# A change to a kernel

A Trainium2 kernel in raw Bass. Each change is traced through the code before it is run; then its result is given, and at the end why.

## The inputs

From the reference program:

~~~python
kernel_name = 'mk_gps_d1_gnn_r8_e88e23'
~~~

The reference program's inputs, by name, type and shape:

~~~text
x: float32 [6250, 256]
src: int32 [100000]
dst: int32 [100000]
L0_gnn_W1: float32 [256, 256]
L0_gnn_att_src1: float32 [4, 64]
L0_gnn_att_dst1: float32 [4, 64]
L0_gnn_b1: float32 [256]
L0_gnn_W2: float32 [256, 256]
L0_gnn_att_src2: float32 [4, 64]
L0_gnn_att_dst2: float32 [4, 64]
L0_gnn_b2: float32 [256]
L0_mix_Wqkv: float32 [1536, 256]
L0_mix_Wout: float32 [256, 512]
L0_mix_bout: float32 [256]
L0_ffn_gate_w: float32 [256, 16]
L0_ffn_gate_b: float32 [16]
L0_ffn_w1: float32 [16, 256, 512]
L0_ffn_b1: float32 [16, 512]
L0_ffn_w2: float32 [16, 512, 256]
L0_ffn_b2: float32 [16, 256]
L0_ffn_gamma: float32 [256]
L0_ffn_beta: float32 [256]
~~~

## The kernel

This version passes the check below. Parts that the changes do not touch are left out, as marked.

~~~python
from contextlib import ExitStack
import numpy as np
import concourse.bass as bass
from concourse import mybir
F32 = mybir.dt.float32
BF16 = mybir.dt.bfloat16
I32 = mybir.dt.int32
U32 = mybir.dt.uint32
ALU = mybir.AluOpType
ACT = mybir.ActivationFunctionType
AX = mybir.AxisListType
ds = bass.ds
P = 128
N = 6250
E = 100000
C = 256
H = 4
CH = C // H
NT = (N + P - 1) // P
# ... lines 20 to 26 left out
GW = C + H
# ... lines 28 to 36 left out
NX = 16
# ... lines 38 to 44 left out
class Chain:
    def __init__(self, eng, sem):
        self.eng, self.sem, self.base, self.n = eng, sem, 0, 0
# ... lines 48 to 51 left out
    def hold(self, ins, tick):
        self.n += 1
        ins.then_inc(self.sem, 1)
        hold(self.eng, self.sem, self.base + self.n, tick)
# ... lines 56 to 77 left out
BUFS = 4
# ... lines 79 to 81 left out
    skewed(eng, NT, BUFS, BUFS, 1, [(o, told(step)) for o, step in stages])
def uses(q, n=NT):
    return len(range(q, n, BUFS))
def later(i, n):
    return not isinstance(i, int) or i >= n
def build(nc, a, out):
# ... lines 88 to 94 left out
    xf_d = scratch("xf_d", ((NT + 1) * P, GW))
    moe_d = scratch("moe_d", ((NT + 1) * P, C))
    spare_d = scratch("spare_d", (2, P, P))
    weights_in = nc.alloc_semaphore(name="weights_in")
    with ExitStack() as top:
        def sb(name, shape, dt=F32, ctx=top):
            return ctx.enter_context(nc.sbuf_tensor(name, shape, dt))
        def stage(program, *args):
            own = []
            def sem(name):
                own.append(nc.alloc_semaphore(name=name))
                return own[-1]
            program(nc, *args, sem)
            nc.clear_and_free_semaphores(own)
            nc.all_engine_barrier()
        ident = sb("ident", [P, P])
        ones = sb("ones", [P, P])
        eps = sb("eps", [P, 1])
# ... lines 113 to 118 left out
        w1 = sb("w1", [P, NX, 2, FF])
        acc = sb("acc", [P, NT + 3, GW])
        extra = acc[:, NT, 0:4 * (NT + 1)].rearrange("p (t c) -> p t c", c=4)
        with ExitStack() as gnn:
            identb = sb("identb", [P, P], BF16, gnn)
            iota = sb("iota", [P, P], BF16, gnn)
            mixM = sb("mixM", [P, 2, C], F32, gnn)
# ... lines 126 to 147 left out
            stage(prepare_edges, a, srcp, ident, identb, ones, iota, eps, code, lower, upper, first_tile, passes)
            spare = w1[:, 14:16].rearrange("p e k f -> p (e k f)")
            ahead = w1[:, 12:16].rearrange("p e k f -> p (e k f)")
            hidden = (a, table[1], ident, dtab, wext1, spare)
            combine = (a, xnT_d, xf_d, moe_d, ident, ones, eps, mixM, hot, extra, w1, weights_in, ahead)
            stage(project_inputs, a, xnT_d, table[0], ident, eps, acc, dtab, dotsT, wkvT, wq, woutT, wext1)
            stage(bounds, 0, ident, ones, acc, dtab, own, peak, parts, wide)
            stage(maxima, 0, srcp, table[0], ident, identb, iota, own, peak, parts, wide, windows)
            stage(gat_edges, 0, srcp, table[0], *edges, attention, hidden)
            stage(bounds, 1, ident, ones, acc, dtab, own, peak, parts, wide)
            stage(maxima, 1, srcp, table[1], ident, identb, iota, own, peak, parts, wide, windows)
            stage(gat_edges, 1, srcp, table[1], *edges, None, combine)
        with ExitStack() as ffn:
            w2 = sb("w2", [P, NX, FF // P, C], F32, ffn)
# ... lines 162 to 168 stand in the diff
        def sb(name, shape, dt=F32):
            return ctx.enter_context(nc.sbuf_tensor(name, shape, dt))
        iota_i = sb("iota_i", [P, P], I32)
# ... lines 172 to 181 left out
        rows = sb("rows", [1, 2 * P])
# ... lines 183 to 192 left out
        ps = ctx.enter_context(nc.psum_tensor("pe_ps", [P, 512], F32))
        ps2 = ctx.enter_context(nc.psum_tensor("pe_ps2", [P, 512], F32))
        s = {n: sem("e_" + n) for n in ("filled", "loaded", "stored", "consts", "steps", "turned", "rowed", "spread", "tiled", "zeroed")}
        block = ctx.enter_context(nc.Block())
# ... lines 197 to 199 left out
        def _(sp):
            sp.dma_start(srcp[0:E].rearrange("(p f) -> p f", p=P // 4), a["src"].rearrange("(p f) -> p f", p=P // 4)).then_inc(s["stored"], 16)
            sp.wait_ge(s["filled"], 3)
            sp.dma_start(srcp[E:NC * CE].rearrange("(p t) -> p t", t=KT), zero_i[0:P - REST, :]).then_inc(s["stored"], 16)
            sp.dma_start(dst_i[:, 0:FULL * KT].rearrange("p (k t) -> p k t", t=KT), whole).then_inc(s["loaded"], 16)
            sp.dma_start(dst_i[0:REST, FULL * KT:NC * KT], part).then_inc(s["loaded"], 16)
            sp.dma_start(by_chunk_i[0:FULL, :], a["dst"][0:FULL * CE].rearrange("(k e) -> k e", e=CE)).then_inc(s["loaded"], 16)
            sp.dma_start(by_chunk_i[FULL:NC, 0:REST * KT], a["dst"][FULL * CE:E].rearrange("(k e) -> k e", k=1)).then_inc(s["loaded"], 16)
            sp.wait_ge(s["stored"], 32)
        @block.gpsimd
        def _(pool):
            pool.memset(ones[:], 1.0)
            pool.memset(eps[:], EPS)
            pool.memset(ident[:], 0.0).then_inc(s["zeroed"], 1)
            pool.iota(iota_i[:], pattern=[[1, P]], base=0, channel_multiplier=0)
            pool.iota(partition_i[:], pattern=[[0, 1]], base=0, channel_multiplier=1)
            pool.wait_ge(s["zeroed"], 1)
            pool.affine_select(out=ident[:], in_=ident[:], compare_op=ALU.not_equal, fill=1.0, base=0,
                               pattern=[[-1, P]], channel_multiplier=1).then_inc(s["consts"], 1)
        @block.vector
        def _(dve):
# ... lines 221 to 228 left out
            dve.wait_ge(s["loaded"], 64)
# ... lines 230 to 238 left out
            dve.wait_ge(s["turned"], 1)
# ... lines 240 to 271 left out
        def _(pe):
            pe.wait_ge(s["consts"], 1)
            pe.wait_ge(s["tiled"], 1)
            pe.transpose(ps[0:1, 0:P], ends[:, 0:1], ident[:])
            pe.transpose(ps[0:1, P:2 * P], ends[:, 1:2], ident[:]).then_inc(s["turned"], 1)
            pe.wait_ge(s["rowed"], 1)
            pe.matmul(ps2[:, 0:2 * NC], ones[0:1, :], spread_row[:].rearrange("o a k -> o (a k)"), start=True, stop=True).then_inc(s["spread"], 1)
def project_inputs(nc, a, xnT_d, table, ident, eps, acc, dtab, dotsT, wkvT, wq, woutT, wext1, sem):
    with ExitStack() as ctx:
        def sb(name, shape, dt=F32):
            return ctx.enter_context(nc.sbuf_tensor(name, shape, dt))
        def pb(name, shape):
            return ctx.enter_context(nc.psum_tensor(name, shape, F32))
# ... lines 285 to 293 left out
        mv = sb("mv", [P, 2, 2])
        rs = sb("rs", [P, 2, 2])
# ... lines 296 to 300 left out
        loaded, steps, turned, moved = sem("i_loaded"), sem("i_steps"), sem("i_turned"), sem("i_moved")
        first_block = ExitStack()
        block = first_block.enter_context(nc.Block())
        @block.sync
        def _(sp):
            sp.dma_start(wext[:, :, 0:C], a["L0_gnn_W1"].rearrange("(k p) n -> p k n", p=P)).then_inc(loaded, 16)
            sp.dma_start(att[:, 0, :], a["L0_gnn_att_src1"].rearrange("(o h) c -> o (h c)", o=1).to_broadcast([P, C])).then_inc(loaded, 16)
            sp.dma_start(att[:, 1, :], a["L0_gnn_att_dst1"].rearrange("(o h) c -> o (h c)", o=1).to_broadcast([P, C])).then_inc(loaded, 16)
            sp.dma_start(wext1[:, :, 0:C], a["L0_gnn_W2"].rearrange("(k p) n -> p k n", p=P)).then_inc(loaded, 16)
            sp.dma_start(att1[:, 0, :], a["L0_gnn_att_src2"].rearrange("(o h) c -> o (h c)", o=1).to_broadcast([P, C])).then_inc(loaded, 16)
            sp.dma_start(att1[:, 1, :], a["L0_gnn_att_dst2"].rearrange("(o h) c -> o (h c)", o=1).to_broadcast([P, C])).then_inc(loaded, 16)
            sp.dma_start(wkv[:], a["L0_mix_Wqkv"][MI:3 * MI, :].rearrange("(k p) c -> p k c", p=P)).then_inc(loaded, 16)
            sp.dma_start(wq, a["L0_mix_Wqkv"][0:MI, :].rearrange("(k p) c -> p k c", p=P)).then_inc(loaded, 16)
            sp.dma_start(wout[:], a["L0_mix_Wout"].rearrange("(k p) c -> p k c", p=P)).then_inc(loaded, 16)
# ... lines 315 to 338 left out
        def _(pe):
            pe.wait_ge(loaded, 144)
            for g in range(6):
                if g:
                    pe.wait_ge(moved, g)
                for j in range(4):
                    if g < 4:
                        kc, q = g // 2, g % 2
                        ins = pe.transpose(psW[:, j * P:(j + 1) * P], wkv[:, 4 * q + j, kc * P:(kc + 1) * P], ident[:])
                    else:
                        ins = pe.transpose(psW[:, j * P:(j + 1) * P], wout[:, g - 4, j * P:(j + 1) * P], ident[:])
                ins.then_inc(turned, 1)
# ... lines 351 to 355 left out
        def _(sp):
            def load(i, q):
                r = rows_of(i)
                if later(i, BUFS):
                    sp.wait_ge(s["xn"], i - BUFS + 1)
                sp.dma_start(x[0:r, q, :], a["x"][ds(i * P, r), :]).then_inc(s[f"x_in{q}"], 16)
            tiles(sp, (0, load))
        @block2.gpsimd
        def _(pool):
            def store_h(i, q):
                pool.wait_ge(s["h_out"], i * 2 + 2)
                pool.dma_start(table[ds(i * P, P), :], acc[:, ds(i, 1), :].rearrange("p o f -> p (o f)")).then_inc(s["h_stored"], 16)
            tiles(pool, (0, store_h))
            pool.wait_ge(s["h_stored"], 16 * NT)
        @block2.vector
        def _(dve):
            first, norm = Chain(dve, s["first"]), Chain(dve, s["norm"])
            def stats(i, q):
# ... lines 374 to 377 left out
            def normalise(i, q):
# ... lines 379 to 386 left out
        def _(act):
            def project(i, q):
# ... lines 389 to 391 left out
            def root(i, q):
                act.wait_ge(s["stats"], i + 1)
                act.activation(rs[:, q % 2, 0:1], mv[:, q % 2, 1:2], ACT.Sqrt, bias=eps[:, 0:1]).then_inc(s["root"], 1)
            def turned(i, q):
# ... lines 396 to 406 left out
        def _(pe):
            def project(i, q):
# ... lines 409 to 414 left out
            def turn(i, q):
# ... lines 416 to 433 left out
def bounds(nc, layer, ident, ones, acc, dtab, own, peak, parts, wide, sem):
    with ExitStack() as ctx:
        def sb(name, shape, dt=F32):
            return ctx.enter_context(nc.sbuf_tensor(f"{name}_{layer}", shape, dt))
# ... lines 438 to 445 left out
        ps = ctx.enter_context(nc.psum_tensor(f"bd_ps{layer}", [P, 512], F32))
        s = {n: sem(f"bd{layer}_{n}") for n in ("steps", "ends", "turned", "diagonal", "spread")}
        block = ctx.enter_context(nc.Block())
# ... lines 449 to 473 left out
        def _(pe):
            pe.wait_ge(s["ends"], 1)
            pe.transpose(ps[0:2 * H, 0:P], ends[:], ident[:]).then_inc(s["turned"], 1)
            pe.wait_ge(s["diagonal"], 1)
            pe.matmul(ps[:, 256:256 + 2 * H], ones[0:2 * H, :], diag[:], start=True, stop=True).then_inc(s["spread"], 1)
# ... lines 479 to 481 left out
def maxima(nc, layer, srcp, table, ident, identb, iota, own, peak, parts, wide, windows, sem):
    with ExitStack() as ctx:
        def sb(name, shape, dt=F32):
            return ctx.enter_context(nc.sbuf_tensor(f"{name}_{layer}", shape, dt))
        def pb(name, shape, dt=F32):
            return ctx.enter_context(nc.psum_tensor(f"{name}_{layer}", shape, dt))
# ... lines 488 to 509 left out
        block = ctx.enter_context(nc.Block())
        def passes_over(eng, begin, step, end=None):
            rounds = eng.value_load(passes[0:1, 0:1], min_val=1, max_val=NT + 1)
# ... lines 513 to 521 left out
        def _(sp):
            def step(g, c):
                sp.wait_ge(s["read"], g + 1)
                sp.dma_start(idx[:], srcp[ds(c * CE, CE)].rearrange("(p t) -> p t", t=KT)).then_inc(s["idx_in"], 16)
            with far(sp):
                passes_over(sp, lambda r: None, step)
        @block.gpsimd
        def _(pool):
            def step(g, c):
                hold(pool, s["idx_in"], g * 16 + 16, s["tick"])
                for k in range(KT):
                    pool.indirect_dma_start(out=G[:, k, :], out_offset=None, in_=table,
                                            in_offset=bass.IndirectOffsetOnAxis(ap=idx[:, k:k + 1], axis=0)).then_inc(s["g_in"], 16)
            with far(pool):
                passes_over(pool, lambda r: None, step)
# ... lines 537 to 585 left out
        def _(act):
            def step(g, c):
                act.wait_ge(s["turned"], g + 1)
                act.activation(hotT[:], psT[:], ACT.Copy).then_inc(s["hotT"], 1)
            with far(act):
                passes_over(act, lambda r: None, step)
# ... lines 592 to 610 left out
def gat_edges(nc, layer, srcp, table, identb, iota, acc, own, peak, parts, windows, attention, last, sem):
    with ExitStack() as ctx:
        def sb(name, shape, dt=F32):
            return ctx.enter_context(nc.sbuf_tensor(f"{name}_{layer}", shape, dt))
        def pb(name, shape, dt=F32):
            return ctx.enter_context(nc.psum_tensor(f"{name}_{layer}", shape, dt))
# ... lines 617 to 633 left out
        if attention:
            xnT_d, eps, wkvT, wq, woutT, zmix, sq, ks, vs, xnT, dotsT, mixM = attention
            a, table_out, ident, dtab, wext, scratch = last
# ... lines 637 to 644 left out
            bias = scratch[:, 2 * C:2 * C + 2]
        else:
            a, xnT_d, xf_d, moe_d, ident, ones, eps, mixM, pair_hot, extra, w1, weights_in, scratch = last
# ... lines 648 to 658 left out
            hidden, xf, xfT, beta, gate = part(C), part(C), part(C), part(C), part(2 * NX).rearrange("p (k e) -> p k e", k=2)
            bias = part(2 * C)
            gbias = part(NX)
            logits = part(NT * NX).rearrange("p (t e) -> p t e", e=NX)
            st, mv, rs = part(6), part(2), part(3)
# ... lines 664 to 679 left out
        s = {n: sem(f"g{layer}_{n}") for n in names}
        block = ctx.enter_context(nc.Block())
        assert NC == 2 * NT
        PER_STORE = 16 if attention else 32
        def chunks(eng, begin, end, *stages):
            rounds = eng.value_load(passes[0:1, 0:1], min_val=1, max_val=NT + 1)
# ... lines 686 to 698 left out
        def nothing(r):
            pass
        def new_pass(eng):
            return lambda r: hold(eng, s["pass"], r * 2 + 2, s["tick"])
        def new_dest(eng):
            return lambda r: hold(eng, s["dests"], r + 1, s["tick"])
        def both_new(eng):
            def begin(r):
                new_pass(eng)(r)
                new_dest(eng)(r)
            return begin
        def dest_of(eng, i):
            return eng.value_load(dest[0:1, ds(i, 1)], min_val=0, max_val=NT + 2)
        @block.sync
        def _(sp):
            def load(g, c, q, par, use):
                sp.wait_ge(s["logits"], g + 1)
                sp.dma_start(idx[:, q, :], srcp[ds(c * CE, CE)].rearrange("(p t) -> p t", t=KT)).then_inc(s[f"idx_in{q}"], 16)
            sp.sem_inc(s["stored"], PER_STORE)
            if attention:
                for kc in range(2):
                    sp.dma_start(bias[:, kc:kc + 1], a["L0_gnn_b1"][kc * P:(kc + 1) * P].rearrange("(p o) -> p o", o=1)).then_inc(s["constants"], 16)
                def load_x(t, i, b, use):
# ... lines 722 to 732 stand in the diff
                sp.dma_start(beta, a["L0_ffn_beta"].rearrange("(o c) -> o c", o=1).to_broadcast([P, C])).then_inc(s["constants"], 16)
                sp.dma_start(gate, a["L0_ffn_gate_w"].rearrange("(k p) e -> p k e", p=P)).then_inc(s["constants"], 16)
                sp.dma_start(gbias, a["L0_ffn_gate_b"].rearrange("(o e) -> o e", o=1).to_broadcast([P, NX])).then_inc(s["constants"], 16)
                def load_x(t, i, b, use):
                    n = rows_of(i)
# ... lines 738 to 748 stand in the diff
            hold(sp, s["stored"], rounds * (PER_STORE * NT) + PER_STORE, s["tick"])
        @block.gpsimd
        def _(pool):
            steps = Chain(pool, s["dest_steps"])
            def dests():
                pool.tensor_scalar(dest[:], iota[0:1, 0:NT], behind[:, 0:1], float(NT + 2), ALU.add, ALU.min).then_inc(s["dests"], 1)
            def gather(g, c, q, par, use):
                pool.wait_ge(s[f"idx_in{q}"], 16 * use + 16)
                hold(pool, s["added"], g + 1, s["tick"])
# ... lines 758 to 760 left out
            def next_dests(r):
                hold(pool, s["stored"], r * (PER_STORE * NT) + PER_STORE * (NT + 1), s["tick"])
                pool.tensor_scalar(behind[:], behind[:], -SPREAD, None, ALU.add).then_inc(s["dest_steps"], 1)
                hold(pool, s["dest_steps"], r + 2, s["tick"])
# ... lines 765 to 771 left out
        def _(dve):
            dve.sem_inc(s["logits"], SLOTS)
            dve.sem_inc(s["target_read"], 1)
            dve.sem_inc(s["acc"], 4)
            dve.tensor_copy(code_r[:], code[:]).then_inc(s["pass"], 1)
            dve.tensor_copy(window_tile[:], first_tile[:]).then_inc(s["pass"], 1)
            dve.tensor_tensor(own[:], own[:], peak[:], ALU.subtract).then_inc(s["own"], 1)
# ... lines 779 to 788 left out
            def one_hot(g, c, q, par, use):
                for k in range(KT):
                    dve.tensor_scalar(hot[:, q, k, :], iota[:], code_r[:, ds(c * KT + k, 1)], None, ALU.is_equal).then_inc(s["hot"], 1)
# ... lines 792 to 798 stand in the diff
                dve.wait_ge(s["target_read"], g + 2)
                dve.wait_ge(s[f"g_in{q}"], 16 * KT * use + 16 * KT)
# ... lines 801 to 806 stand in the diff
                dve.tensor_tensor(f, f, w, ALU.mult).then_inc(s["scaled"], 1)
            def gain(g, c, q, par, use):
                first = dve.value_load(window_tile[0:1, ds(c, 1)], min_val=0, max_val=NT)
                dve.wait_ge(s["added"], g + 1 + SLOTS)
                for half_of, mask in enumerate((lower, upper)):
                    dve.wait_ge(s["acc"], g * 2 + 4)
                    into = acc[:, ds(first + half_of, 1), :].rearrange("p o f -> p (o f)")
                    dve.scalar_tensor_tensor(into, psA[:, par, 0:GW], mask[:, ds(c, 1)], into, ALU.mult, ALU.add).then_inc(s["acc"], 1)
            def denominators(t, i, b, use):
# ... lines 816 to 818 left out
                hold(dve, s["acc"], t * 4 + (8 if isinstance(i, int) and i == NT - 1 else 10), s["tick"])
                d = dest_of(dve, i)
                dve.reciprocal(rden[:], acc[:, ds(d, 1), C:GW].rearrange("p o h -> p (o h)")).then_inc(s["rden"], 1)
            def next_pass(r):
# ... lines 823 to 829 left out
            if attention:
                def sums(t, i, b, use):
                    dve.wait_ge(s["squared"], t + 1)
                    dve.tensor_reduce(ss[:, 0, :], sq.rearrange("p a (g d) -> p (a g) d", d=MD), AX.X, ALU.add).then_inc(s["kvsum"], 1)
                def keys(t, i, b, use):
                    key.at(t * 2)
                    dve.wait_ge(s["kvroot"], t + 1)
                    key.link(dve.reciprocal(ss[:, 2, :], ss[:, 1, :]))
                    key.link(dve.tensor_tensor(rkv[:], ss[:, 2, 0:MH], ss[:, 2, MH:2 * MH], ALU.mult))
                    dve.wait_ge(s["dots"], t + SLOTS)
                    dve.tensor_tensor(ks.rearrange("p (g d) -> p g d", d=MD), psKV[:, 0, :].rearrange("p (g d) -> p g d", d=MD),
                                      rkv[:].rearrange("p (g d) -> p g d", d=1).to_broadcast([P, MH, MD]), ALU.mult).then_inc(s["ks"], 1)
# ... lines 842 to 848 stand in the diff
                        dve.tensor_scalar(dotsT[h * MD:(h + 1) * MD, hp, h * MD:(h + 1) * MD], psM[h * MD:(h + 1) * MD, hp * P + h * MD:hp * P + (h + 1) * MD],
                                          1.0 / N, None, ALU.mult).then_inc(s["end"], 1)
# ... lines 851 to 853 left out
                dve.tensor_copy(mixM[:].rearrange("p k f -> p (k f)"), psM[:, 0:2 * C])
            else:
                steps = Chain(dve, s["end"])
                def stats(t, i, b, use):
                    hold(dve, s["mixed"], t + 1 + SLOTS, s["tick"])
                    dve.bn_stats(st, psY[:, 0:C]).then_inc(s["halves"], 1)
                    hold(dve, s["halves"], t + 1, s["tick"])
                    dve.bn_aggr(mv, st).then_inc(s["moments"], 1)
                def with_beta(t, i, b, use):
                    d = dest_of(dve, i)
                    dve.wait_ge(s["yb"], t + 1)
                    dve.tensor_tensor(acc[:, ds(d, 1), 0:C].rearrange("p o f -> p (o f)"), psY[:, 0:C], beta, ALU.add).then_inc(s["yb"], 1)
                def scales(t, i, b, use):
                    dve.wait_ge(s["root"], t + 1)
                    dve.reciprocal(rs[:, 1:2], rs[:, 0:1]).then_inc(s["inverse"], 1)
                    dve.wait_ge(s["inverse"], t + 1)
                    dve.scalar_tensor_tensor(rs[:, 2:3], mv[:, 0:1], -1.0, rs[:, 1:2], ALU.mult, ALU.mult).then_inc(s["scale"], 1)
                dve.wait_ge(s["number"], 1)
                steps.link(dve.tensor_copy(number[:], number_i[:]))
# ... lines 873 to 879 stand in the diff
                for k in range(2):
                    l = masked if k else logits
# ... lines 882 to 889 left out
                dve.tensor_tensor(gap[:], top[:, :, 1], top[:, :, 0], ALU.subtract).then_inc(s["gap"], 1)
                dve.wait_ge(s["exp"], 1)
                steps.link(dve.tensor_scalar(one[:], gap[:], 1.0, None, ALU.add))
                steps.link(dve.reciprocal(one[:], one[:]))
# ... lines 894 to 899 left out
        def _(act):
# ... lines 901 to 904 left out
            def floats(g, c, q, par, use):
                act.wait_ge(s["hot"], g * KT + KT)
                act.wait_ge(s["added"], g + 1)
                act.activation(hotf[:, q, :, :], hot[:, q, :, :], ACT.Copy).then_inc(s["hotf"], 1)
            def turned(g, c, q, par, use):
                act.wait_ge(s["turned"], g + 1)
                act.activation(hotT[:, q, :, :], psT[:], ACT.Copy).then_inc(s["hotT"], 1)
            def exps(g, c, q, par, use):
# ... lines 913 to 915 left out
            def divide(t, i, b, use):
# ... lines 917 to 924 left out
            if attention:
                def squares(t, i, b, use):
# ... lines 927 to 930 left out
                    act.wait_ge(s["dots"], t + 1)
                    act.activation(vs[b], psKV[:, 1, :], ACT.Copy).then_inc(s["vs"], 1)
                def roots(t, i, b, use):
                    act.wait_ge(s["kvsum"], t + 2)
                    act.activation(ss[:, 1, :], ss[:, 0, :], ACT.Sqrt, bias=eps[:, 0:1], scale=1.0 / MD).then_inc(s["kvroot"], 1)
                def relu(t, i, b, use):
                    act.wait_ge(s["fin_turned"], t + 2)
                    act.wait_ge(s["projected"], t + 1)
                    for kc in range(2):
                        ins = act.activation(hidT[:, kc, :], psF[:, kc * P:(kc + 1) * P], ACT.Relu, bias=bias[:, kc:kc + 1])
                    ins.then_inc(s["relu"], 1)
                def copies(t, i, b, use):
                    d = dest_of(act, i)
                    act.wait_ge(s["projected"], t + 2)
                    act.wait_ge(s["stored"], t * 16 + 16)
# ... lines 946 to 955 stand in the diff
                def root(t, i, b, use):
                    act.wait_ge(s["moments"], t + 1)
                    act.activation(rs[:, 0:1], mv[:, 1:2], ACT.Sqrt, bias=eps[:, 0:1]).then_inc(s["root"], 1)
                def normalise(t, i, b, use):
                    act.wait_ge(s["scale"], t + 1)
                    act.wait_ge(s["fin_turned"], t + 1)
                    act.wait_ge(s["stored"], t * 32 + 32)
                    act.activation(xf, psY[:, 0:C], ACT.Identity, bias=rs[:, 2:3], scale=rs[:, 1:2]).then_inc(s["xf"], 1)
                def xf_turned(t, i, b, use):
                    act.wait_ge(s["fin_turned"], t + 2)
                    act.wait_ge(s["gated"], t + 1)
                    act.activation(xfT, psX[:, 0:2 * P], ACT.Copy).then_inc(s["xfT"], 1)
# ... lines 968 to 977 stand in the diff
        def _(pe):
            pe.sem_inc(s["added"], SLOTS)
            pe.sem_inc(s["fin_turned"], 1)
            def targets(g, c, q, par, use):
# ... lines 982 to 984 left out
                if attention and later(c, 1):
                    pe.wait_ge(s["scaled"], g)
                for k in range(KT):
                    ins = pe.matmul(psD[:, 2 * k:2 * k + 2, :, :].rearrange("p g c h -> p (g c h)"), hotT[:, q, k, :], dwin[:, q, :], start=True, stop=True)
                ins.then_inc(s["targets"], 1)
            def turn(g, c, q, par, use):
# ... lines 991 to 994 left out
                ins.then_inc(s["turned"], 1)
            def add(g, c, q, par, use):
                pe.wait_ge(s["hotf"], g + 1)
                pe.wait_ge(s["scaled"], g + 1)
# ... lines 999 to 1002 left out
            if attention:
                def values(t, i, b, use):
# ... lines 1005 to 1009 left out
                def keys(t, i, b, use):
# ... lines 1011 to 1014 left out
                def dots(t, i, b, use):
# ... lines 1016 to 1018 left out
                    for hp in range(4):
                        ins = pe.matmul(psM[:, hp * P:(hp + 1) * P], vs[b][0:r, hp * P:(hp + 1) * P], ks[0:r, hp * P:(hp + 1) * P],
                                        start=(not later(i, 1) and hp == 0), stop=(r == LAST), skip_group_check=True)
                    ins.then_inc(s["dots"], 1)
                def fin_turn(t, i, b, use):
                    pe.wait_ge(s["hidden"], t + 2)
                    pe.wait_ge(s["out"], t * 2 + 4)
                    for kc in range(2):
                        ins = pe.transpose(psF[:, kc * P:(kc + 1) * P], hidden[:, kc * P:(kc + 1) * P], ident[:])
                    ins.then_inc(s["fin_turned"], 1)
                def project(t, i, b, use):
                    pe.wait_ge(s["relu"], t + 1)
                    for kc in range(2):
                        ins = pe.matmul(psF[:, 0:HW], hidT[:, kc, :], wext[:, kc, :], start=(kc == 0), stop=(kc == 1))
                    ins.then_inc(s["projected"], 1)
                pe.sem_inc(s["dots"], SLOTS)
# ... lines 1035 to 1041 stand in the diff
                ins.then_inc(s["end"], 1)
                pe.wait_ge(s["end"], 10)
                for kc in range(2):
# ... lines 1045 to 1047 left out
            else:
                def mix(t, i, b, use):
                    pe.wait_ge(s[f"x_in{b}"], 32 * use + 32)
                    pe.wait_ge(s["hidden"], t + 2)
                    pe.wait_ge(s["xf"], t + 1)
                    for kc in range(2):
                        pe.matmul(psY[:, 0:C], xnT[b][:, kc * P:(kc + 1) * P], mixM[:, kc, :], start=(kc == 0), stop=False)
                    pe.matmul(psY[:, 0:C], ident[:], x[b], start=False, stop=False)
                    pe.matmul(psY[:, 0:C], ones[0:1, :], bias[0:1, 0:C], start=False, stop=False)
                    pe.matmul(psY[:, 0:C], ident[:], hidden, start=False, stop=True).then_inc(s["mixed"], 1)
                def fin_turn(t, i, b, use):
                    pe.wait_ge(s["xf"], t + 2)
                    pe.wait_ge(s["xfT"], t + 1)
                    for kc in range(2):
                        ins = pe.transpose(psX[:, kc * P:(kc + 1) * P], xf[:, kc * P:(kc + 1) * P], ident[:])
                    ins.then_inc(s["fin_turned"], 1)
                def gates(t, i, b, use):
                    pe.wait_ge(s["xfT"], t + 2)
                    pe.wait_ge(s["gate_logits"], t + 1)
                    for kc in range(2):
                        ins = pe.matmul(psG[:, 0:NX], xfT[:, kc * P:(kc + 1) * P], gate[:, kc, :], start=(kc == 0), stop=(kc == 1))
                    ins.then_inc(s["gated"], 1)
                pe.sem_inc(s["mixed"], SLOTS)
# ... lines 1071 to 1077 stand in the diff
            return ctx.enter_context(nc.sbuf_tensor(name, shape, dt))
        GROUP = 3
        groups = [range(g, min(g + GROUP, NT)) for g in range(0, NT, GROUP)]
        rest = w1e[:].rearrange("p a k f -> p (a k f)")[:, NT * 2 * NX:]
        b1, across, before, number = rest[0:NX * FF // P, 0:P], rest[:, P:2 * P], rest[:, 2 * P:3 * P], rest[:, 3 * P:3 * P + NT]
# ... lines 1083 to 1085 left out
        total, carry = (work[:, o:o + size].rearrange("p (e t) -> p e t", t=NT) for o in (size, 2 * size))
# ... lines 1087 to 1108 left out
        ps = [ctx.enter_context(nc.psum_tensor(f"ops{n}", [P, 512], F32)) for n in range(4)]
# ... lines 1110 to 1112 left out
        s = {n: sem("o_" + n) for n in ("consts", "steps", "both", "ranked", "pads", "slots", "places", "tokens", "listed", "b1", "b1T", "extra",
                                        "upto", "column", "past", "owner")}
        block = ctx.enter_context(nc.Block())
# ... lines 1116 to 1118 left out
        def _(sp):
            sp.dma_start(xf_d.rearrange("(t p) c -> p t c", p=P)[:, :, C:GW], extra).then_inc(s["extra"], 16)
            sp.wait_ge(s["extra"], 16)
        @block.scalar
        def _(act):
            act.dma_start(b1, a["L0_ffn_b1"].rearrange("e (k p) -> (e k) p", p=P)).then_inc(s["b1"], 16)
            act.dma_start(w1[:, NX - 4:NX, :, :], a["L0_ffn_w1"][NX - 4:NX].rearrange("e (k p) f -> p e k f", p=P)).then_inc(weights_in, 16)
            for e in range(0, NX, 4):
                act.dma_start(w2[:, e:e + 4, :, :], a["L0_ffn_w2"][e:e + 4].rearrange("e (k p) f -> p e k f", p=P)).then_inc(weights_in, 16)
            act.wait_ge(s["b1T"], 1)
            act.activation(b1T[:].rearrange("p e k -> p (e k)"), psB[:, 0:NX * FF // P], ACT.Copy)
            for g, group in enumerate(groups):
                act.wait_ge(s["places"], g + 1)
                for m, i in enumerate(group):
                    pair = places[:, g % 2, 2 * m:2 * m + 2, :]
                    act.activation(pair, pair, ACT.Copy, scale=number[:, i:i + 1]).then_inc(s["tokens"], 1)
        @block.gpsimd
        def _(pool):
            pool.memset(before, 1.0).then_inc(s["pads"], 1)
            pool.iota(across_i[:], pattern=[[1, P]], base=0, channel_multiplier=0).then_inc(s["consts"], 1)
            pool.iota(number_i[:], pattern=[[P, NT]], base=1, channel_multiplier=1).then_inc(s["consts"], 1)
            pool.wait_ge(s["pads"], 1)
            pool.affine_select(out=before, in_=before, compare_op=ALU.is_gt, fill=0.0, base=0,
                               pattern=[[1, P]], channel_multiplier=-1).then_inc(s["consts"], 1)
# ... lines 1143 to 1234 left out
def experts(nc, a, xf_d, moe_d, spare_d, ident, expert, expert_f, token, landed, w1, w1e, w2, b1T, acc, weights_in, sem):
    with ExitStack() as ctx:
        def sb(name, shape, dt=F32):
            return ctx.enter_context(nc.sbuf_tensor(name, shape, dt))
        def pb(name):
            return ctx.enter_context(nc.psum_tensor(name, [P, 2, 512], F32))
# ... lines 1241 to 1244 left out
        scaled = sb("xscaled", [P, 2, C])
# ... lines 1246 to 1251 left out
        block = ctx.enter_context(nc.Block())
# ... lines 1253 to 1259 left out
        def _(sp):
            def bias(j, q):
                e = expert_of(sp, j)
                if later(j, 2):
                    sp.wait_ge(s["o"], j - 1)
                sp.dma_start(b2[:, q % 2, :], a["L0_ffn_b2"][ds(e, 1), :].to_broadcast([P, C])).then_inc(s[f"b2_{q % 2}"], 16)
            pairs(sp, (0, bias))
        @block.scalar
        def _(act):
            def turned(j, q):
                act.wait_ge(s["turned"], j + 1)
                if later(j, 2):
                    act.wait_ge(s["hid_ps"], j - 1)
                act.activation(xT[:, q % 2, :, :].rearrange("p k f -> p (k f)"), psX[:, q % 2, 0:2 * P], ACT.Copy).then_inc(s["xT"], 1)
            def weights(j, q):
# ... lines 1275 to 1277 left out
                act.activation(w1e[:, q % 2, :, :].rearrange("p k f -> p (k f)"), w1[:, ds(e, 1), :, :].rearrange("p o k f -> p (o k f)"), ACT.Copy).then_inc(s["w1e"], 1)
            def scale(j, q):
                act.wait_ge(s["o"], j + 1)
                if later(j, 2):
                    act.wait_ge(s[f"summed{q % 2}"], (j - q % 2) * 8 + 16)
                act.activation(scaled[:, q % 2, :], o[:, q % 2, 0:C], ACT.Copy, scale=weight[:, ds(j, 1)]).then_inc(s["scaled"], 1)
# ... lines 1284 to 1286 left out
        def _(dve):
# ... lines 1288 to 1293 left out
            def relu(j, q):
# ... lines 1295 to 1309 left out
            def result(j, q):
                dve.wait_ge(s["o_ps"], j + 1)
                dve.wait_ge(s[f"b2_{q % 2}"], (j - q % 2) * 8 + 16)
                if later(j, 2):
                    dve.wait_ge(s["scaled"], j - 1)
# ... lines 1315 to 1318 left out
        def _(pe):
            def turn(j, q):
# ... lines 1321 to 1325 left out
                ins.then_inc(s["turned"], 1)
# ... lines 1327 to 1347 left out
        def _(pool):
            def gather(j, q):
                hold(pool, s["source"], j + 1, s["tick"])
                pool.indirect_dma_start(out=x[:, q, :], out_offset=None, in_=xf_d,
                                        in_offset=bass.IndirectOffsetOnAxis(ap=source[:, q:q + 1], axis=0)).then_inc(s[f"x{q}"], 16)
            def add(j, q):
                all_before = [pool.value_load(landed[0:1, b, ds(j, 1)], min_val=16, max_val=8 * XT + 32) for b in range(2)]
                pool.wait_ge(s["scaled"], j + 1)
                pool.wait_ge(s["target"], j + 1)
                for b in range(2):
                    hold(pool, s[f"summed{b}"], all_before[b], s["tick"])
                pool.indirect_dma_start(out=moe_d, out_offset=bass.IndirectOffsetOnAxis(ap=target[:, q % 2:q % 2 + 1], axis=0),
                                        in_=scaled[:, q % 2, :], in_offset=None, compute_op=ALU.add).then_inc(s[f"summed{q % 2}"], 16)
            for b in range(2):
                pool.dma_start(spare_d[b], ident[:]).then_inc(s[f"summed{b}"], 16)
# ... lines 1363 to 1381 stand in the diff
            return lambda i, q, u: step(i, q)
        def deep(eng, *stages):
            skewed(eng, NT, DEEP, DEEP, 1, [(o, told(step)) for o, step in stages])
        @block.sync
        def _(sp):
# ... lines 1387 to 1393 stand in the diff
        def _(pool):
            def store(i, q):
                r = rows_of(i)
                pool.wait_ge(s["o"], i + 1)
                pool.dma_start(out[ds(i * P, r), :], o[0:r, q, :]).then_inc(s[f"out{q}"], 16)
            deep(pool, (0, store))
            for q in range(DEEP):
                pool.wait_ge(s[f"out{q}"], 16 * len(range(q, NT, DEEP)))
        @block.scalar
        def _(act):
# ... lines 1404 to 1415 stand in the diff
                dve.wait_ge(s[f"moe{q}"], (i - q) * 2 + 16)
# ... lines 1417 to 1441 stand in the diff
def kernel(**inputs):
    import numpy as _np
# ... lines 1444 to 1448 left out
    for name in _INS:
        array = _np.ascontiguousarray(inputs[name])
        arrays[f"in_{name}"] = array
        args[name] = nc.dram_tensor(f"in_{name}", array.shape, _mybir.dt.from_np(array.dtype), kind="ExternalInput").ap()
# ... lines 1453 to 1456 left out
~~~

## The check

Each version is built for the chip and then run in the instruction-level simulator with its race detector on. The run must end, and the outputs must be finite and agree with the reference within bounds. A version can fail by a data race, a semaphore race, a deadlock, NaN or inf, wrong values, a read of memory that it has not written, or a refusal by the build. The simulator fills memory that was never written with NaN and refuses most reads of bytes that still belong to an earlier tile.

## Change 1, to the kernel above

~~~diff
--- before.py
+++ after.py
@@ -162,7 +162,7 @@
             b1T = sb("b1T", [P, NX, FF // P], F32, ffn)
             stage(order, a, xf_d, ident, ones, hot, extra, token, expert_f, expert, landed, acc, w1, w1e, w2, b1T, weights_in)
             stage(experts, a, xf_d, moe_d, spare_d, ident, expert, expert_f, token, landed, w1, w1e, w2, b1T, acc, weights_in)
-        stage(finish, a, moe_d, out, eps, acc)
+        stage(finish, a, moe_d, out, eps, ident, acc)
     nc.clear_and_free_semaphores([weights_in])
 def prepare_edges(nc, a, srcp, ident, identb, ones, iota, eps, code, lower, upper, first_tile, passes, sem):
     with ExitStack() as ctx:
@@ -722,11 +722,7 @@
                     sp.wait_ge(s["values_ps"], t + 1)
                     sp.wait_ge(s["keys_ps"], t + 1)
                     sp.dma_start(xnT[b], xnT_d[ds(i, 1), :, :].rearrange("o p f -> (o p) f")).then_inc(s[f"xn_in{b}"], 16)
-                def store(t, i, b, use):
-                    d = dest_of(sp, i)
-                    sp.wait_ge(s["out"], t * 2 + 6)
-                    sp.dma_start(table_out[ds(i * P, P), :], acc[:, ds(d, 1), :].rearrange("p o f -> p (o f)")).then_inc(s["stored"], 16)
-                rounds = chunks(sp, both_new(sp), nothing, (0, load), (0, load_x, True), (8, store, True))
+                rounds = chunks(sp, nothing, nothing, (0, load), (1, load_x, True))
             else:
                 sp.dma_start(bias[0:1, 0:C], a["L0_gnn_b2"].rearrange("(o c) -> o c", o=1)).then_inc(s["constants"], 16)
                 sp.dma_start(bias[0:1, C:2 * C], a["L0_mix_bout"].rearrange("(o c) -> o c", o=1)).then_inc(s["constants"], 16)
@@ -738,11 +734,8 @@
                     sp.wait_ge(s["mixed"], t + 1)
                     sp.dma_start(x[b][0:n, :], a["x"][ds(i * P, n), :]).then_inc(s[f"x_in{b}"], 16)
                     sp.dma_start(xnT[b], xnT_d[ds(i, 1), :, :].rearrange("o p f -> (o p) f")).then_inc(s[f"x_in{b}"], 16)
-                def store(t, i, b, use):
-                    sp.wait_ge(s["xf"], t + 2)
-                    sp.dma_start(xf_d[ds(i * P, P), 0:C], xf).then_inc(s["stored"], 16)
-                    sp.dma_start(moe_d[ds(i * P, P), :], xf).then_inc(s["stored"], 16)
-                rounds = chunks(sp, both_new(sp), nothing, (0, load), (3, load_x, True), (8, store, True))
+                rounds = chunks(sp, nothing, nothing, (0, load), (6, load_x, True))
+                sp.wait_ge(s["xf"], 2)
                 for rows in (xf_d, moe_d):
                     sp.dma_start(rows[NT * P:(NT + 1) * P, 0:C], xf).then_inc(s["constants"], 16)
                 sp.wait_ge(s["constants"], 112)
@@ -792,7 +785,7 @@
                 tile = dve.value_load(window_tile[0:1, ds(c, 1)], min_val=0, max_val=NT)
                 chain.at(g * STEPS)
                 blend(dve, chain, dwin[:, q, :], half[:, q, :], parts, tile, lower[:, ds(c, 1)], upper[:, ds(c, 1)]).then_inc(s["dwin"], 1)
-            def weigh(g, c, q, par, use):
+            def edge_logits(g, c, q, par, use):
                 logit.at(g * 2)
                 dve.wait_ge(s["targets"], g + 1)
                 dve.tensor_reduce(both[:], (psD if attention else psD[:]).rearrange("p k c h -> p k h c"), AX.X, ALU.add).then_inc(s["target_read"], 1)
@@ -801,6 +794,7 @@
                 logit.link(dve.tensor_tensor(z[:], target, G[:, q, :, C:GW], ALU.add))
                 logit.link(dve.scalar_tensor_tensor(z[:], z[:], SLOPE, z[:], ALU.mult, ALU.max))
                 dve.tensor_tensor(t[:], z[:], maximum, ALU.subtract).then_inc(s["logits"], 1)
+            def edge_scale(g, c, q, par, use):
                 dve.wait_ge(s["weights"], g * 2 + 2)
                 f = G[:, q, :, 0:C].rearrange("p k (h c) -> p k h c", h=H)
                 w = psW[:, 0:KT * H].rearrange("p (k h c) -> p k h c", k=KT, c=1).to_broadcast([P, KT, H, CH])
@@ -842,7 +836,7 @@
                 key = Chain(dve, s["key"])
                 dve.sem_inc(s["kvsum"], 1)
                 dve.sem_inc(s["ks"], 1)
-                rounds = chunks(dve, both_new(dve), next_pass, (0, one_hot), (4, keys, True), (1, weigh), (2, gain), (4, denominators, True), (3, sums, True))
+                rounds = chunks(dve, both_new(dve), next_pass, (1, edge_logits), (0, one_hot), (6, keys, True), (1, edge_scale), (3, gain), (5, denominators, True), (5, sums, True))
                 hold(dve, s["dots"], rounds * NT + SLOTS, s["tick"])
                 for hp in range(4):
                     for h in range(2):
@@ -873,7 +867,7 @@
                 dve.wait_ge(s["constants"], 80)
                 dve.tensor_tensor(bias[0:1, 0:C], bias[0:1, 0:C], bias[0:1, C:2 * C], ALU.add).then_inc(s["bias"], 1)
                 dve.memset(acc[:, NT + 2, :], 4.0).then_inc(s["yb"], 1)
-                rounds = chunks(dve, both_new(dve), next_pass, (0, one_hot), (7, scales, True), (1, weigh), (2, gain), (4, denominators, True), (6, stats, True), (6, with_beta, True))
+                rounds = chunks(dve, both_new(dve), next_pass, (1, edge_logits), (0, one_hot), (8, scales, True), (1, edge_scale), (3, gain), (5, denominators, True), (7, stats, True), (7, with_beta, True))
                 hold(dve, s["gate_logits"], rounds * NT + 1, s["tick"])
                 steps.link(dve.tensor_tensor(logits, logits, gbias.rearrange("p (t e) -> p t e", t=1).to_broadcast([P, NT, NX]), ALU.add))
                 wide = number[:].rearrange("p (t e) -> p t e", t=1).to_broadcast([P, NT, NX])
@@ -946,10 +940,14 @@
                     act.wait_ge(s["hidden"], t + (2 if isinstance(i, int) and i == NT - 1 else 3))
                     act.activation(acc[:, ds(d, 1), :].rearrange("p o f -> p (o f)"), psF[:, 0:GW], ACT.Copy).then_inc(s["out"], 1)
                     act.activation(dtab[:, ds(d, 1), :].rearrange("p o f -> p (o f)"), psF[:, GW:HW], ACT.Copy).then_inc(s["out"], 1)
+                def store(t, i, b, use):
+                    d = dest_of(act, i)
+                    act.wait_ge(s["out"], t * 2 + 6)
+                    act.dma_start(table_out[ds(i * P, P), :], acc[:, ds(d, 1), :].rearrange("p o f -> p (o f)")).then_inc(s["stored"], 16)
                 act.sem_inc(s["vs"], 1)
                 act.sem_inc(s["out"], 4)
                 act.wait_ge(s["constants"], 32)
-                chunks(act, new_dest(act), nothing, (4, roots, True), (5, divide, True), (0, floats), (0, turned), (3, squares, True), (1, exps), (6, relu, True), (7, copies, True))
+                chunks(act, new_dest(act), nothing, (9, store, True), (6, roots, True), (1, exps), (0, floats), (0, turned), (6, divide, True), (5, squares, True), (7, relu, True), (8, copies, True))
             else:
                 for e in range(0, NX - 4, 4):
                     act.dma_start(w1[:, e:e + 4, :, :], a["L0_ffn_w1"][e:e + 4].rearrange("e (k p) f -> p e k f", p=P)).then_inc(weights_in, 16)
@@ -968,10 +966,14 @@
                 def gates(t, i, b, use):
                     act.wait_ge(s["gated"], t + 2)
                     act.activation(logits[:, ds(i, 1), :].rearrange("p o f -> p (o f)"), psG[:, 0:NX], ACT.Copy).then_inc(s["gate_logits"], 1)
+                def store(t, i, b, use):
+                    act.wait_ge(s["xf"], t + 2)
+                    act.dma_start(xf_d[ds(i * P, P), 0:C], xf).then_inc(s["stored"], 16)
+                    act.dma_start(moe_d[ds(i * P, P), :], xf).then_inc(s["stored"], 16)
                 act.sem_inc(s["xf"], 1)
                 act.sem_inc(s["xfT"], 1)
                 act.sem_inc(s["gate_logits"], 1)
-                chunks(act, new_dest(act), nothing, (7, root, True), (11, gates, True), (9, xf_turned, True), (5, divide, True), (0, floats), (0, turned), (1, exps), (7, normalise, True))
+                chunks(act, new_dest(act), nothing, (9, store, True), (8, root, True), (1, exps), (0, floats), (0, turned), (12, gates, True), (10, xf_turned, True), (6, divide, True), (8, normalise, True))
                 act.wait_ge(s["gap"], 1)
                 act.activation(gap[:], gap[:], ACT.Exp).then_inc(s["exp"], 1)
         @block.tensor
@@ -1035,7 +1037,7 @@
                 pe.sem_inc(s["values_ps"], SLOTS)
                 pe.sem_inc(s["keys_ps"], SLOTS)
                 pe.sem_inc(s["projected"], 1)
-                chunks(pe, nothing, nothing, (5, dots, True), (1, targets), (0, turn), (7, project, True), (6, fin_turn, True), (2, add), (1, values, True), (2, keys, True))
+                chunks(pe, nothing, nothing, (1, targets), (8, project, True), (0, turn), (7, fin_turn, True), (7, dots, True), (2, add), (3, values, True), (4, keys, True))
                 pe.wait_ge(s["end"], 8)
                 for hp in range(4):
                     ins = pe.matmul(psKV[:, hp // 2, (hp % 2) * C:(hp % 2 + 1) * C], dotsT[:, hp, :], woutT[:, hp, :], start=True, stop=True)
@@ -1071,7 +1073,7 @@
                 pe.sem_inc(s["gated"], 1)
                 pe.wait_ge(s["constants"], 80)
                 pe.wait_ge(s["bias"], 1)
-                chunks(pe, nothing, nothing, (8, fin_turn, True), (6, mix, True), (10, gates, True), (1, targets), (0, turn), (2, add))
+                chunks(pe, nothing, nothing, (1, targets), (7, mix, True), (11, gates, True), (0, turn), (9, fin_turn, True), (2, add))
 def order(nc, a, xf_d, ident, ones, hot, extra, token, expert_f, expert, landed, acc, w1, w1e, w2, b1T, weights_in, sem):
     with ExitStack() as ctx:
         def sb(name, shape, dt=F32):
@@ -1363,19 +1365,21 @@
             pairs(pool, (0, gather), (6, add))
             for b in range(2):
                 pool.wait_ge(s[f"summed{b}"], 16 * len(range(b, XT, 2)) + 16)
-def finish(nc, a, moe_d, out, eps, acc, sem):
+def finish(nc, a, moe_d, out, eps, ident, acc, sem):
     with ExitStack() as ctx:
         def sb(name, shape, dt=F32):
             return ctx.enter_context(nc.sbuf_tensor(name, shape, dt))
         DEEP = 8
         gamma = sb("gamma", [P, C])
         moe = sb("fmoe", [P, DEEP, C])
-        unit = sb("funit", [P, BUFS, C])
+        centred = sb("fcentred", [P, BUFS, C])
+        inverse = sb("finverse", [P, BUFS, P])
         st = sb("fst", [P, BUFS, 6])
         mv = sb("fmv", [P, BUFS, 2])
-        rs = sb("frs", [P, BUFS, 3])
+        rs = sb("frs", [P, BUFS, 2])
         o = sb("fo", [P, DEEP, C])
-        s = {n: sem("f_" + n) for n in ("loaded", "halves", "inverse", "scaled", "stats", "root", "scale", "unit", "o", "tick")}
+        ps = ctx.enter_context(nc.psum_tensor("fps", [P, BUFS, 512], F32))
+        s = {n: sem("f_" + n) for n in ("loaded", "halves", "stats", "root", "reciprocal", "centred", "inverse", "summed", "o", "tick")}
         s.update({f"{n}{q}": sem(f"f_{n}{q}") for n in ("moe", "out") for q in range(DEEP)})
         block = ctx.enter_context(nc.Block())
         def told(step):
@@ -1387,7 +1391,7 @@
             sp.dma_start(gamma[:], a["L0_ffn_gamma"].rearrange("(o e) -> o e", o=1).to_broadcast([P, C])).then_inc(s["loaded"], 16)
             def load(i, q):
                 if later(i, DEEP):
-                    sp.wait_ge(s["unit"], i - DEEP + 1)
+                    sp.wait_ge(s["centred"], i - DEEP + 1)
                 sp.dma_start(moe[:, q, :], moe_d[ds(i * P, P), :]).then_inc(s[f"moe{q}"], 16)
             deep(sp, (0, load))
         @block.gpsimd
@@ -1404,12 +1408,17 @@
             def root(i, q):
                 act.wait_ge(s["stats"], i + 1)
                 act.activation(rs[:, q % BUFS, 0:1], mv[:, q % BUFS, 1:2], ACT.Sqrt, bias=eps[:, 0:1]).then_inc(s["root"], 1)
-            def unit_rows(i, q):
-                act.wait_ge(s["scale"], i + 1)
+            def copy(i, q):
+                act.wait_ge(s["summed"], i + 1)
+                if later(i, DEEP):
+                    act.wait_ge(s[f"out{q}"], (i - q) * 2)
+                act.activation(o[:, q, :], ps[:, q % BUFS, 0:C], ACT.Copy).then_inc(s["o"], 1)
+            def invert(i, q):
+                act.wait_ge(s["reciprocal"], i + 1)
                 if later(i, BUFS):
-                    act.wait_ge(s["scaled"], i - BUFS + 1)
-                act.activation(unit[:, q % BUFS, :], moe[:, q, :], ACT.Identity, bias=rs[:, q % BUFS, 2:3], scale=rs[:, q % BUFS, 1:2]).then_inc(s["unit"], 1)
-            deep(act, (3, unit_rows), (1, root))
+                    act.wait_ge(s["summed"], i - BUFS + 1)
+                act.activation(inverse[:, q % BUFS, :], ident[:], ACT.Copy, scale=rs[:, q % BUFS, 1:2]).then_inc(s["inverse"], 1)
+            deep(act, (4, copy), (1, root), (2, invert))
         @block.vector
         def _(dve):
             def stats(i, q):
@@ -1417,25 +1426,32 @@
                 dve.bn_stats(st[:, q % BUFS, :], moe[:, q, :]).then_inc(s["halves"], 1)
             def moments(i, q):
                 if later(i, BUFS):
-                    dve.wait_ge(s["unit"], i - BUFS + 1)
+                    dve.wait_ge(s["root"], i - BUFS + 1)
+                    dve.wait_ge(s["centred"], i - BUFS + 1)
                 hold(dve, s["halves"], i + 1, s["tick"])
                 dve.bn_aggr(mv[:, q % BUFS, :], st[:, q % BUFS, :]).then_inc(s["stats"], 1)
+            def centre(i, q):
+                dve.wait_ge(s["stats"], i + 1)
+                if later(i, BUFS):
+                    dve.wait_ge(s["summed"], i - BUFS + 1)
+                dve.scalar_tensor_tensor(centred[:, q % BUFS, :], moe[:, q, :], mv[:, q % BUFS, 0:1], gamma[:], ALU.subtract, ALU.mult).then_inc(s["centred"], 1)
             def invert(i, q):
                 dve.wait_ge(s["root"], i + 1)
-                dve.reciprocal(rs[:, q % BUFS, 1:2], rs[:, q % BUFS, 0:1]).then_inc(s["inverse"], 1)
-            def shift(i, q):
-                dve.wait_ge(s["inverse"], i + 1)
-                dve.scalar_tensor_tensor(rs[:, q % BUFS, 2:3], mv[:, q % BUFS, 0:1], -1.0, rs[:, q % BUFS, 1:2], ALU.mult, ALU.mult).then_inc(s["scale"], 1)
-            def times_gamma(i, q):
-                dve.wait_ge(s["unit"], i + 1)
-                if later(i, DEEP):
-                    dve.wait_ge(s[f"out{q}"], (i - q) * 2)
-                dve.tensor_tensor(o[:, q, :], unit[:, q % BUFS, :], gamma[:], ALU.mult).then_inc(s["scaled"], 1)
-            def add_y(i, q):
-                dve.wait_ge(s["scaled"], i + 1)
-                dve.tensor_tensor(o[:, q, :], o[:, q, :], acc[:, ds(i, 1), 0:C].rearrange("p o f -> p (o f)"), ALU.add).then_inc(s["o"], 1)
+                if later(i, BUFS):
+                    dve.wait_ge(s["inverse"], i - BUFS + 1)
+                dve.reciprocal(rs[:, q % BUFS, 1:2], rs[:, q % BUFS, 0:1]).then_inc(s["reciprocal"], 1)
             dve.wait_ge(s["loaded"], 16)
-            deep(dve, (1, moments), (4, times_gamma), (0, stats), (2, invert), (2, shift), (5, add_y))
+            deep(dve, (1, moments), (0, stats), (2, invert), (2, centre))
+        @block.tensor
+        def _(pe):
+            def total(i, q):
+                if later(i, BUFS):
+                    pe.wait_ge(s["o"], i - BUFS + 1)
+                pe.matmul(ps[:, q % BUFS, 0:C], ident[:], acc[:, ds(i, 1), 0:C].rearrange("p o f -> p (o f)"), start=True, stop=False)
+                pe.wait_ge(s["centred"], i + 1)
+                pe.wait_ge(s["inverse"], i + 1)
+                pe.matmul(ps[:, q % BUFS, 0:C], inverse[:, q % BUFS, :], centred[:, q % BUFS, :], start=False, stop=True).then_inc(s["summed"], 1)
+            deep(pe, (2, total))
 _INS = ["x", "src", "dst", "L0_gnn_W1", "L0_gnn_att_src1", "L0_gnn_att_dst1", "L0_gnn_b1", "L0_gnn_W2", "L0_gnn_att_src2",
         "L0_gnn_att_dst2", "L0_gnn_b2", "L0_mix_Wqkv", "L0_mix_Wout", "L0_mix_bout", "L0_ffn_gate_w", "L0_ffn_gate_b",
         "L0_ffn_w1", "L0_ffn_b1", "L0_ffn_w2", "L0_ffn_b2", "L0_ffn_gamma", "L0_ffn_beta"]
~~~

### Trace

1. The diff, in order.
- `finish` call and signature: `ident` is added.
- gat_edges, attention branch, SP: `store` is removed, `both_new(sp)` becomes `nothing`, `load_x` moves from offset 0 to 1.
- gat_edges, else branch, SP: `store` is removed, begin becomes `nothing`, `load_x` moves from 3 to 6, `sp.wait_ge(s["xf"], 2)` is added before the two DMAs of `xf` into the rows after tile NT-1.
- DVE: `weigh` is split into `edge_logits` and `edge_scale`; both stage lists change.
- ACT: both layers gain `store` (queue ACT, sem `stored`); lists change.
- PE: both lists change.
- `finish`: rewritten with `centred`, `inverse`, four PSUM banks `fps`, a PE block and semaphores `reciprocal`, `centred`, `inverse`, `summed`.

2. Offsets. `chunks` is left out, but `denominators` waits `acc` at t*4+10 (4 initial, 2 per chunk), so tile t needs chunks up to 2t+2. With the old `gain` at 2 and `denominators` at 4, this fits tile t running at step 2t+offset. New: 3 and 5, so step 2t+5 runs gain for chunk 2t+2 just before. Consistent; the last tile uses 8.

3. Does the split of `weigh` lose an order? DVE step s: `edge_logits(s-1)`, `one_hot(s)`, a tile stage, `edge_scale(s-1)`. `edge_scale` waits `weights` at g*2+2, so `exps(g)` has read `t` before `edge_logits(g+1)` rewrites it. PE `targets(s-1)` in layer 0 waits `scaled` >= s-1, given by `edge_scale(s-2)` one step earlier. ACT runs `exps(s-1)` before `floats(s)`, and `edge_logits` precedes both producers on DVE. No cycle. Slot waits of `one_hot` at the unprinted lines cannot be checked.

4. Does the layer 0 tail deadlock? For tile t: `sums` DVE 2t+5, `roots` ACT 2t+6, `keys` DVE 2t+6, `dots` PE 2t+7. `divide` ACT 2t+6, `fin_turn` PE 2t+7, `relu` ACT 2t+7, `project` PE 2t+8, `copies` ACT 2t+8, `store` ACT 2t+9.
- `fin_turn(t)` needs `out` >= 2t+4, given by `copies(t-1)` at ACT 2t+6.
- `copies(t-1)` needs `hidden` >= t+2, which `divide(t)` gives earlier in the same ACT step.
- `copies(t)` needs `stored` >= 16t+16: the initial 16 plus stores 0..t-1, the last issued at ACT step 2t+7.

For t=0 the initial 16 serves; for t=24 the need is 400 = 16 + 24*16; for t=48 it is 784. `store(t)` waits `out` >= 2t+6, exactly after `copies(t)`. Closed.

5. Layer 1 order. `divide` 2t+6, `mix` 2t+7, `stats` 2t+7, `root` ACT 2t+8, `scales` DVE 2t+8, `normalise` ACT 2t+8, `store` 2t+9, `fin_turn` 2t+9, `xf_turned` 2t+10, PE `gates` 2t+11, ACT `gates` 2t+12. `normalise(t)` waits `stored` >= 32t+32, given by `store(t-1)` at ACT 2t+7, and `fin_turned` >= t+1, given by `fin_turn(t-1)` at PE 2t+7. `mix(t)` waits `xf` >= t+1 from `normalise(t-1)` at ACT 2t+6. Each producer lies in an earlier step or earlier in the needed step. No deadlock.

6. What went with the removed SP `store` in layer 1? It carried `sp.wait_ge(s["xf"], t + 2)` for every tile, so SP used to leave `chunks` only after `normalise` of the last tile. Now SP runs only `load` and `load_x`. The last `load` (chunk 97) waits `logits` >= g+1; with SLOTS initially added, that is an `edge_logits` SLOTS chunks back. The last `load_x` waits `mixed` >= t+1, again with SLOTS initially added, so it reaches only `mix(t-SLOTS)`, which itself follows `normalise(t-SLOTS-1)`.

7. What orders the two DMAs that follow? The lines are `sp.wait_ge(s["xf"], 2)` and `sp.dma_start(rows[NT * P:(NT + 1) * P, 0:C], xf).then_inc(s["constants"], 16)`. `act.sem_inc(s["xf"], 1)` starts the count at 1, so 2 means that `normalise(0)` is done, long past by then. `xf` is one buffer, `part(C)`, with no slot index. ACT still has to run `normalise` for the tiles t-SLOTS to t of the last pass, each writing `xf`.

8. Does `normalise` wait for these DMAs? Its waits are `scale`, `fin_turned` and `stored`. The DMAs increment `constants`, whose other printed waiters use 80, passed before the loops; only SP waits 112. `stored` counts only the ACT stores: 32 per tile. So nothing makes `normalise(48)` wait for these two SP reads of `xf`, and nothing makes the reads wait for `normalise(48)`. `hold(sp, s["stored"], ...)` comes after the DMAs are issued. The DMA page of the Trainium skill says a DMA is known to be complete only by its semaphore's full increment, so issue on SP orders no ACT write.

9. Could the values make it harmless? The padding rows take any finite `xf`, so numbers may well be right. The overlap on SBUF `xf` remains: DMA read against ACTIVATE write, unordered. An end-of-pass action inside `chunks` on SP could order it, but both SP callbacks are `nothing`, so the printed code supplies none.

10. `finish`, briefly. PE reads `inverse` and `centred` after waits on both; `total(i)` waits `o` >= i-3 before rewriting bank i%4, given by `copy(i-4)`. Each PSUM tile slice is 512 fp32, one bank. The group is start on the first matmul, accumulate on the second, adjacent on PE and with no other group in that bank. ACT `copy(i)` at step i+4 follows PE step i+2. `moe` slots are released by `centred`, after `stats` on DVE. Operands are SBUF fp32 into PSUM and legal. Nothing fails here.

11. Forecast. Layer 0, the stage orders and `finish` hold up on the printed lines. The fault met first is in layer 1: SP's final reads of `xf` are gated by `xf` >= 2 alone, while the last tiles' `normalise` rewrites the same bytes. It does not depend on data, and a detector that looks for ordering should report it as a data race.

Verdict before the run: it fails with a data race (chance of passing: 12 in 100).

### Result

The version failed with a data race.

~~~text
RaceCondition: Single-core race (core 0)
WRITE(w1) without proper synchronization with prior op READ(w1) that updates g1_constants to 112, but this WRITE only waited on g1_constants >= 80 since its last clear or decrement (32 increments before that are not counted). The prior op is SDMA packets on HWDGE queue of SP (qSPDynamicHW) engines 0,1,2,3,4,5,6,7,8,9,10,11,12,13,14,15 (#415 on engine 0).
Prior Instruction I-9138 :  SP DMACopy out=[dt.float32@moe_d_set+1605632:[[256, 128], [1, 256]]] in=[dt.float32@w1_set+14080:[[16384, 128], [1, 256]]] queue=qSPDynamicHW mode=Copy oob_is_err=True cce_op=AluOpType.bypass single_packet=False ant_dge_precooked=True  update:S[g1_constants]+=16
Current Instruction I-13825 : ACT Activation wait:S[g1_stored]>=R[Activation_tmp_13822] out=[dt.float32@w1_set+14080:[[16384, 128], [1, 256]]] in=[dt.float32@psY_1_set:[[512, 128], [1, 256]], dt.float32@w1_set+16202:[[16384, 128], [1, 1]], dt.float32@w1_set+16201:[[16384, 128], [1, 1]], 0] func=ActivationFunctionType.Identity  update:S[g1_xf]++1
~~~

## Trying a fix

Steps 7 and 8 found this: the READ is SP's padding-row DMA of `xf` (`w1_set+14080`), whose increments bring `g1_constants` to 112; the WRITE is ACT's `normalise`, which waits only `g1_stored`. A repair must make SP wait for every `normalise`: `xf` at `rounds * NT + 1`.

~~~diff
--- before.py
+++ after.py
@@ -736,5 +736,5 @@
                     sp.dma_start(xnT[b], xnT_d[ds(i, 1), :, :].rearrange("o p f -> (o p) f")).then_inc(s[f"x_in{b}"], 16)
                 rounds = chunks(sp, nothing, nothing, (0, load), (6, load_x, True))
-                sp.wait_ge(s["xf"], 2)
+                hold(sp, s["xf"], rounds * NT + 1, s["tick"])
                 for rows in (xf_d, moe_d):
                     sp.dma_start(rows[NT * P:(NT + 1) * P, 0:C], xf).then_inc(s["constants"], 16)
~~~

`xf` starts at 1 and gains one per tile and round, so `rounds * NT + 1` is its final count and no `normalise` follows it. ACT never waits for these two DMAs, so no cycle arises, and `constants` at 112 still covers them before the block ends. The risk is a wrong count, which would deadlock, or a fault hidden in `order`, `experts` or the rewritten `finish`, which may not have run yet. The printed waits of `finish` look closed. Chance of passing: 84 in 100.

The patched version passed the check.

The pass confirms the cause and the count; which tile raced stays unknown, and the patched version was not run on a chip. The patch cures the fault, and the copies no longer overlap any `normalise`. The bodies of `hold` and `chunks` are left out: that `hold` waits for at least its count, and that `chunks` runs each tile stage NT times a round, is read from printed uses such as `hold(sp, s["stored"], rounds * (PER_STORE * NT) + PER_STORE, s["tick"])`.

"waits only `g1_stored`" is false: `normalise` also waits `scale` and `fin_turned`. "must make SP wait" is too strong, as the two copies could also be issued on ACT, as `store` now is, behind the same wait on `xf`; too low a count would race, not deadlock.

## Why change 1 failed

The rule, for an engine's write and an SP DMA's read of the same bytes, is that the write needs an ordered wait on the completion of that prior read, or the read must be ordered after the last write; it is the race detector's, as its message words the first half. Before the change, `sp.wait_ge(s["xf"], t + 2)` in SP's `store` met the second half for every tile, the last included.

On a chip the read and the write are equally unordered, so padding rows could mix two tiles. Whether that reaches `out` rests on left-out consumer lines: unclear.

The trace in hindsight. Steps 6 to 8 decided it, and their conclusion holds.

Step 8 is false in "`stored` counts only the ACT stores": SP's `sp.sem_inc(s["stored"], PER_STORE)` adds 32 first, which is what lets `normalise(0)` pass its 32. The conclusion stands, as that increment precedes the copies.

Step 3 is false in "Slot waits of `one_hot` at the unprinted lines": the body of `one_hot` is printed in full, partly in the diff, and holds no slot wait; only its helper `blend` is left out. Steps 2 to 5 used the left-out `chunks`, and step 4 also an unprinted start of `hidden`. Step 9's guess that values stay right is not settled. Step 10 on `finish` is consistent with the pass, as the patched version leaves `finish` alone.

To carry over. When an instruction moves to another queue together with its wait, check which later instructions on the old queue relied on that wait, and whether what replaces it orders them against every write of the bytes they read.
